# A change to a kernel

A Trainium2 kernel in Tile for eight cores. Each change is traced through the code before it is run; then its result is given, and at the end why.

## The inputs

From the reference program:

~~~python
kernel_name = 'mk_macaron_d1_jaxref_r8_037da5'
~~~

The reference program's inputs, by name, type and shape, before any split over the cores:

~~~text
L0_attn_hidden_states: bfloat16 [16, 256, 128]
L0_attn_W_qkv: bfloat16 [128, 512]
L0_attn_W_g: bfloat16 [128, 256]
L0_attn_W_proj: bfloat16 [256, 128]
L0_attn_decay: bfloat16 [8]
L0_ffn_Wq: bfloat16 [128, 128]
L0_ffn_bq: bfloat16 [128]
L0_ffn_Wk: bfloat16 [128, 128]
L0_ffn_bk: bfloat16 [128]
L0_ffn_Wv: bfloat16 [128, 128]
L0_ffn_bv: bfloat16 [128]
L0_ffn_Wo: bfloat16 [128, 128]
L0_ffn_bo: bfloat16 [128]
L0_ffn_router_w: bfloat16 [128, 1]
L0_ffn_router_b: bfloat16 [1]
L0_ffn_W1: bfloat16 [4, 128, 512]
L0_ffn_b1: bfloat16 [4, 512]
L0_ffn_W2: bfloat16 [4, 512, 128]
L0_ffn_b2: bfloat16 [4, 128]
L0_ffn_ln1_g: bfloat16 [128]
L0_ffn_ln1_b: bfloat16 [128]
L0_ffn_ln2_g: bfloat16 [128]
L0_ffn_ln2_b: bfloat16 [128]
~~~

## The kernel

This version passes the check below.

~~~python
import numpy as np
import ml_dtypes
from concourse import mybir
from concourse.libnrt import PhysicalAddress, get_dma_mask_from_physical, logical_to_physical_core_id
BF = mybir.dt.bfloat16
F32 = mybir.dt.float32
I32 = mybir.dt.int32
ALU = mybir.AluOpType
ACT = mybir.ActivationFunctionType
POOL = mybir.EngineType.Pool
SHARD = ("core_a", "core_b", "hbm")
EPS = 1e-5
NB = 2
def input_shard_spec():
    return {"L0_attn_hidden_states": (SHARD, None, None)}
def _bf16_consts():
    eye = np.eye(128)
    cst = np.eye(128)
    cst[:, 127] = 0.0
    cst[127, :127] = -1.0
    cst[127, 127] = 0.0
    row0 = np.zeros((128, 128))
    row0[0, :] = 1.0
    blk = np.kron(np.eye(4), np.full((32, 32), 1.0 / 32))
    kmask = np.zeros((128, 4, 256))
    rmask = np.zeros((128, 2, 256))
    for d in range(128):
        kmask[d, (d // 8) % 4, :] = 1.0
        rmask[d, (d // 16) % 2, :] = 1.0
    e127 = np.zeros((128, 128))
    e127[0, 127] = 1.0
    parts = [eye, cst, row0, blk, np.zeros((128, 128)), e127, kmask.reshape(128, -1), rmask.reshape(128, -1)]
    return np.concatenate(parts, axis=1).astype(ml_dtypes.bfloat16)
def _f32_consts():
    half = 64
    base_scale = (np.arange(0, 128, 2, dtype=np.float64) + 0.4 * 128) / (1.4 * 128)
    pos = np.arange(256, dtype=np.float64)
    scale = base_scale[None, :] ** (pos[:, None] / 512.0)
    inv_freq = 1.0 / 10000.0 ** (np.arange(half, dtype=np.float64) / half)
    ang = pos[:, None] * inv_freq[None, :]
    sin, cos = np.sin(ang), np.cos(ang)
    rep = lambda a: np.repeat(a, 2, axis=1).T
    cq, sq = rep(cos * scale) * 0.25, rep(sin * scale) * 0.25
    ck, sk = rep(cos / scale), rep(sin / scale)
    s = np.arange(128)[:, None]
    t = np.concatenate([np.arange(256), np.arange(128)])[None, :]
    diff = t - s
    expo = np.maximum(diff, 0).astype(np.float64)
    causal = (diff >= 0).astype(np.float64)
    rot = np.concatenate([cq, ck, sq, sk], axis=1)
    return rot.astype(np.float32), np.concatenate([expo, causal], axis=1).astype(np.float32)
def kernel(tc, ins, outs):
    nc = tc.nc
    out = outs[0]
    g = lambda n: ins["L0_" + n]
    pe, ve, sc, po = nc.tensor, nc.vector, nc.scalar, nc.gpsimd
    rot_np, dec_np = _f32_consts()
    cb_d = nc.inline_tensor(_bf16_consts(), name="cb_const")
    rot_d = nc.inline_tensor(rot_np, name="rot_const")
    dec_d = nc.inline_tensor(dec_np, name="dec_const")
    with (
        tc.sbuf_pool(name="cst", bufs=1) as cp,
        tc.sbuf_pool(name="wrk", bufs=2) as wp,
        tc.psum_pool(name="psb", bufs=2) as pb,
        tc.psum_pool(name="pss", bufs=4) as pss,
    ):
        nm = [0]
        def ct(shape, dt, name):
            return cp.tile(shape, dt, name=name)
        def wt(shape, dt, name, bufs=None):
            return wp.tile(shape, dt, name=name, tag=name, bufs=bufs)
        def sm(shape=(128, 512), dt=F32):
            nm[0] += 1
            return pss.tile(list(shape), dt, name=f"sm{nm[0]}", tag="sm")
        def big(shape=(128, 1024)):
            nm[0] += 1
            return pb.tile(list(shape), F32, name=f"bg{nm[0]}", tag="big")
        sc.preload_act_table_set("natural_log_exp_and_others")
        xin = ct([128, NB, 2, 128], BF, "xin")
        cb = ct([128, 6 * 128 + 1536], BF, "cb")
        wq = ct([128, 128], BF, "wq"); wk = ct([128, 128], BF, "wk"); wv = ct([128, 128], BF, "wv"); wo = ct([128, 128], BF, "wo")
        w1 = ct([128, 4, 512], BF, "w1"); w2 = ct([128, 4, 4, 128], BF, "w2")
        wqkv = ct([128, 512], BF, "wqkv"); wg = ct([128, 256], BF, "wg"); wpj = ct([128, 2, 128], BF, "wpj")
        rot = ct([128, 1024], F32, "rot"); dec = ct([128, 768], F32, "dec")
        vec = ct([16, 128], BF, "vec")
        b1r = ct([1, 2048], BF, "b1r"); b2r = ct([1, 512], BF, "b2r")
        xsrc = g("attn_hidden_states").rearrange("b (p j) d -> p b (j d)", p=128)
        for b in range(NB):
            nc.sync.dma_start(out=xin[:, b].rearrange("p j d -> p (j d)"), in_=xsrc[:, b])
        nc.sync.dma_start(out=cb[:], in_=cb_d[:, :])
        nc.sync.dma_start(out=wq[:], in_=g("ffn_Wq")[:, :])
        nc.sync.dma_start(out=wk[:], in_=g("ffn_Wk")[:, :])
        nc.sync.dma_start(out=wv[:], in_=g("ffn_Wv")[:, :])
        po.memset(vec[:], 0.0)
        vrows = ["ffn_bq", "ffn_bv", "ffn_bo", "ffn_ln1_g", "ffn_ln1_b", "ffn_ln2_g", "ffn_ln2_b"]
        for i, nmv in enumerate(vrows):
            po.dma_start(out=vec[i:i + 1, :], in_=g(nmv).rearrange("(o d) -> o d", o=1))
        po.dma_start(out=vec[7:8, :], in_=g("ffn_router_w").rearrange("d o -> o d"))
        po.dma_start(out=vec[8:9, 0:1], in_=g("ffn_router_b").rearrange("(o d) -> o d", o=1))
        po.dma_start(out=vec[9:10, 0:8], in_=g("attn_decay").rearrange("(o d) -> o d", o=1))
        nc.sync.dma_start(out=wo[:], in_=g("ffn_Wo")[:, :])
        nc.sync.dma_start(out=b1r[:], in_=g("ffn_b1").rearrange("(o e) f -> o (e f)", o=1))
        nc.sync.dma_start(out=b2r[:], in_=g("ffn_b2").rearrange("(o e) f -> o (e f)", o=1))
        nc.sync.dma_start(out=w1[:], in_=g("ffn_W1").rearrange("e d f -> d e f"))
        nc.sync.dma_start(out=w2[:], in_=g("ffn_W2").rearrange("e (c p) d -> p e c d", p=128))
        nc.sync.dma_start(out=wqkv[:], in_=g("attn_W_qkv")[:, :])
        nc.sync.dma_start(out=wg[:], in_=g("attn_W_g")[:, :])
        nc.sync.dma_start(out=wpj[:], in_=g("attn_W_proj").rearrange("(c p) d -> p c d", p=128))
        nc.sync.dma_start(out=dec[:], in_=dec_d[:, :])
        nc.sync.dma_start(out=rot[:], in_=rot_d[:, :])
        idn, cst, row0, blk, zer, e127 = (cb[:, 128 * i:128 * i + 128] for i in range(6))
        kmask = cb[:, 768:768 + 1024].rearrange("p (j t) -> p j t", j=4)
        rmask = cb[:, 768 + 1024:768 + 1536].rearrange("p (j t) -> p j t", j=2)
        every = ct([128, 8, 512], BF, "every")
        po.memset(every[:].bitcast(I32), 0)
        epsc = ct([128, 1], F32, "epsc"); ve.memset(epsc[:], EPS)
        onec = ct([128, 1], F32, "onec"); ve.memset(onec[:], 1.0)
        eidx = ct([128, 2, 4], F32, "eidx")
        for e in range(4):
            ve.memset(eidx[:, :, e], float(e))
        vsb = [ct([128, 2, 16, 9], BF, f"vsb{b}") for b in range(NB)]
        n1b = [ct([128, 2, 128], BF, f"n1b{b}") for b in range(NB)]
        for b in range(NB):
            po.memset(vsb[b][:], 1.0)
            po.memset(n1b[b][:], 1.0)
        colp = sm([128, 16], BF)
        pe.transpose(colp[:], vec[:], idn[0:16, 0:16])
        col = ct([128, 16], F32, "col")
        ve.tensor_copy(col[:], colp[:])
        bq_c, bv_c, g1_c, be1_c = col[:, 0:1], col[:, 1:2], col[:, 3:4], col[:, 4:5]
        colb = ct([128, 16], BF, "colb")
        ve.tensor_copy(colb[:], colp[:])
        sel = ct([16, 16, 128], BF, "sel")
        po.tensor_copy(sel[:], idn[0:16, 0:16].unsqueeze(2).to_broadcast([16, 16, 128]))
        bcp = sm([128, 4, 128])
        for k, i in enumerate((3, 7, 5, 6)):
            pe.matmul(bcp[:, k], lhsT=sel[:, i], rhs=vec[:], start=True, stop=True)
        bc = ct([128, 4, 128], F32, "bc")
        ve.tensor_copy(bc[:], bcp[:])
        wkey = ct([128, 128], F32, "wkey"); po.tensor_tensor(out=wkey[:], in0=bc[:, 0], in1=bc[:, 1], op=ALU.mult)
        g2h = ct([128, 128], F32, "g2h"); po.tensor_scalar(out=g2h[:], in0=bc[:, 2], scalar1=0.5, scalar2=1.0, op0=ALU.mult, op1=ALU.mult)
        be2h = ct([128, 128], F32, "be2h"); po.tensor_scalar(out=be2h[:], in0=bc[:, 3], scalar1=0.5, scalar2=1.0, op0=ALU.mult, op1=ALU.mult)
        c0p = sm([128, 16])
        pe.matmul(c0p[:, 0:1], lhsT=colb[:, 4:5].to_broadcast([128, 128]), rhs=colb[:, 7:8], start=True, stop=True)
        pe.matmul(c0p[:, 1:2], lhsT=sel[:, 8], rhs=vec[:, 0:1], start=True, stop=True)
        pe.matmul(c0p[:, 8:16], lhsT=sel[:, 9], rhs=vec[:, 0:8], start=True, stop=True)
        c0s = ct([128, 16], F32, "c0s")
        ve.tensor_copy(c0s[:, 0:2], c0p[:, 0:2])
        c0 = ct([128, 1], F32, "c0"); ve.tensor_tensor(out=c0[:], in0=c0s[:, 0:1], in1=c0s[:, 1:2], op=ALU.add)
        lnd = ct([128, 8], F32, "lnd")
        ve.tensor_scalar(out=lnd[:], in0=c0p[:, 8:16], scalar1=1e-18, scalar2=None, op0=ALU.max)
        sc.activation(lnd[:], lnd[:], ACT.Ln)
        bop = sm([1, 128])
        pe.matmul(bop[:], lhsT=colb[:, 1:2], rhs=wo[:], start=True, stop=False)
        pe.matmul(bop[:], lhsT=idn[0:16, 2:3], rhs=vec[:], start=False, stop=True)
        bo2 = ct([128, 2, 128], BF, "bo2")
        po.memset(bo2[:], 0.0)
        ve.tensor_copy(bo2[0:1], bop[:].unsqueeze(1).to_broadcast([1, 2, 128]))
        t1 = ct([128, 128], BF, "t1")
        ve.tensor_scalar(out=t1[:, 0:127], in0=cst[:, 0:127], scalar1=g1_c, scalar2=None, op0=ALU.mult)
        ve.tensor_copy(t1[:, 127:128], be1_c)
        w1f = ct([128, 4, 512], BF, "w1f")
        cef = ct([128, 4, 128], BF, "cef")
        for e in range(4):
            wps = sm()
            pe.matmul(wps[:], lhsT=t1[:], rhs=w1[:, e], start=True, stop=False)
            pe.matmul(wps[:], lhsT=e127[0:1, :], rhs=b1r[:, e * 512:(e + 1) * 512], start=False, stop=True)
            sc.activation(w1f[:, e], wps[:], ACT.Copy)
        cps = sm()
        pe.matmul(cps[:], lhsT=t1[:], rhs=idn.unsqueeze(1).to_broadcast([128, 4, 128]), start=True, stop=False)
        pe.matmul(cps[:], lhsT=e127[0:1, :], rhs=b2r[:], start=False, stop=True)
        ve.tensor_copy(cef[:], cps[:].rearrange("p (e d) -> p e d", e=4))
        wr = ct([128, 256], BF, "wr")
        wqk = wqkv[:, 0:256].rearrange("p (i two) -> p i two", two=2)
        wrv = wr[:].rearrange("p (i two) -> p i two", two=2)
        po.tensor_scalar(out=wrv[:, :, 0], in0=wqk[:, :, 1], scalar1=-1.0, scalar2=1.0, op0=ALU.mult, op1=ALU.mult)
        po.tensor_copy(wrv[:, :, 1], wqk[:, :, 0])
        vm = ct([128, 8], F32, "vm")
        ve.tensor_reduce(out=vm[:], in_=wqkv[:, 256:512].rearrange("p (h v) -> p h v", h=8), axis=mybir.AxisListType.X, op=ALU.add)
        ve.tensor_scalar(out=vm[:], in0=vm[:], scalar1=-1.0 / 32, scalar2=None, op0=ALU.mult)
        wvc = ct([128, 256], BF, "wvc")
        po.tensor_tensor(out=wvc[:].rearrange("p (h v) -> p h v", h=8), in0=wqkv[:, 256:512].rearrange("p (h v) -> p h v", h=8),
                         in1=vm[:].unsqueeze(2).to_broadcast([128, 8, 32]), op=ALU.add)
        dm = ct([128, 8, 384], BF, "dm")
        def build_decay():
            for h in range(8):
                dtmp = wt([128, 384], F32, "dtmp")
                sc.activation(dtmp[:], dec[:, 0:384], ACT.Exp, scale=lnd[:, h:h + 1])
                po.tensor_tensor(out=dm[:, h], in0=dtmp[:], in1=dec[:, 384:768], op=ALU.mult)
        def stats(src, name):
            mv = wt([128, 2, 2], F32, "mv", 4)
            rs = wt([128, 2], F32, "rs", 4)
            st = wt([128, 2, 6], F32, "st", 4)
            for j in range(2):
                ve.bn_stats(st[:, j], src[:, j])
                ve.bn_aggr(mv[:, j], st[:, j])
            ln = wt([128, 2], F32, "lnv", 4)
            sc.activation(ln[:], mv[:, :, 1], ACT.Ln, bias=epsc[:])
            sc.activation(rs[:], ln[:], ACT.Exp, scale=-0.5)
            return mv, rs
        def norm_t(src, natural):
            mv, rs = stats(src, "a")
            hn = wt([128, 2, 128], BF, "hn")
            for j in range(2):
                ve.tensor_scalar(out=hn[:, j], in0=src[:, j], scalar1=mv[:, j, 0:1], scalar2=rs[:, j:j + 1], op0=ALU.subtract, op1=ALU.mult)
            tp = sm([128, 2, 128], BF)
            for j in range(2):
                pe.transpose(tp[:, j], hn[:, j], idn)
            hT = wt([128, 256], BF, "hT")
            if natural:
                ve.tensor_copy(hT[:].rearrange("d (p j) -> d j p", j=2), tp[:])
            else:
                ve.tensor_copy(hT[:], tp[:].rearrange("d j p -> d (j p)"))
            return hT, rs
        def ffn_attn(b, x):
            hT, rs0 = norm_t(x, False)
            qk = sm()
            pe.matmul(qk[:, 0:256], lhsT=wq[:], rhs=hT[:], start=True, stop=True)
            pe.matmul(qk[:, 256:512], lhsT=wk[:], rhs=hT[:], start=True, stop=True)
            qT = wt([128, 256], BF, "qT"); kT = wt([128, 256], BF, "kT"); kM = wt([128, 4, 256], BF, "kM")
            ve.tensor_scalar(out=qT[:], in0=qk[:, 0:256], scalar1=bq_c, scalar2=None, op0=ALU.add)
            sc.activation(kT[:], qk[:, 256:512], ACT.Copy)
            ve.tensor_tensor(out=kM[:], in0=kT[:].unsqueeze(1).to_broadcast([128, 4, 256]), in1=kmask, op=ALU.mult)
            vp = sm([128, 2, 128])
            for kt in range(2):
                pe.matmul(vp[:, kt], lhsT=hT[:, kt * 128:(kt + 1) * 128], rhs=wv[:], start=True, stop=True)
            sc.activation(vsb[b][:, :, :, 0:8], vp[:].rearrange("p k (h d) -> p k h d", h=16), ACT.Copy)
            pv = sm([128, 2, 16, 9])
            pe.matmul(pv[:].rearrange("p a h d -> p (a h d)"), lhsT=zer, rhs=cb[:, 512:512 + 288], start=True, stop=True)
            for j in range(4):
                for rp in range(2):
                    s = big([128, 2, 2, 256])
                    for kt in range(2):
                        for rr in range(2):
                            r = rp * 2 + rr
                            pe.matmul(s[:, rr, kt], lhsT=kM[32 * r:32 * r + 32, j, kt * 128:(kt + 1) * 128], rhs=qT[32 * r:32 * r + 32, :], start=True, stop=True)
                    pT = wt([128, 2, 2, 256], BF, "pT", 3)
                    sc.activation(pT[:], s[:], ACT.Exp, scale=8.0 ** -0.5)
                    for rr in range(2):
                        h = 4 * (rp * 2 + rr) + j
                        for qt in range(2):
                            for kt in range(2):
                                pe.matmul(pv[:, qt, h, :], lhsT=pT[:, rr, kt, qt * 128:(qt + 1) * 128], rhs=vsb[b][:, kt, h, :],
                                          start=False, stop=True, skip_group_check=True)
            rc = wt([128, 2, 16], F32, "rc")
            ve.reciprocal(rc[:], pv[:, :, :, 8])
            at = wt([128, 2, 128], BF, "at")
            ve.tensor_tensor(out=at[:].rearrange("p a (h d) -> p a h d", h=16), in0=pv[:, :, :, 0:8],
                             in1=rc[:].unsqueeze(3).to_broadcast([128, 2, 16, 8]), op=ALU.mult)
            tp = sm([128, 2, 128], BF)
            for j in range(2):
                pe.transpose(tp[:, j], at[:, j], idn)
            aT = wt([128, 256], BF, "aT")
            ve.tensor_copy(aT[:], tp[:].rearrange("d j p -> d (j p)"))
            op = sm([128, 2, 128])
            pe.matmul(op[:].rearrange("p a d -> p (a d)"), lhsT=row0, rhs=bo2[:].rearrange("p a d -> p (a d)"), start=True, stop=True)
            r1 = wt([128, 2, 128], F32, "r1")
            for j in range(2):
                pe.matmul(op[:, j], lhsT=aT[:, j * 128:(j + 1) * 128], rhs=wo[:], start=False, stop=True, skip_group_check=True)
            for j in range(2):
                ve.scalar_tensor_tensor(out=r1[:, j], in0=x[:, j], scalar=rs0[:, j:j + 1], in1=op[:, j], op0=ALU.mult, op1=ALU.add)
            return r1
        def ffn_moe(b, x, r1, o, relu_act):
            xb = wt([128, 2, 128], F32, "xb")
            po.tensor_tensor(out=xb[:], in0=x[:], in1=be2h[:].unsqueeze(1).to_broadcast([128, 2, 128]), op=ALU.add)
            mv, rs = stats(r1, "b")
            ka = wt([128, 2], F32, "ka")
            for j in range(2):
                scr = wt([128, 128], F32, "scr")
                ve.scalar_tensor_tensor(out=scr[:], in0=r1[:, j], scalar=mv[:, j, 0:1], in1=wkey[:], op0=ALU.subtract, op1=ALU.mult, accum_out=ka[:, j:j + 1])
                ve.tensor_scalar(out=n1b[b][:, j, 0:127], in0=r1[:, j, 0:127], scalar1=mv[:, j, 0:1], scalar2=rs[:, j:j + 1], op0=ALU.subtract, op1=ALU.mult)
            key = wt([128, 2], F32, "key"); ki = wt([128, 2], I32, "ki"); adj = wt([128, 2], F32, "adj"); oh = wt([128, 2, 4], F32, "oh")
            ve.tensor_tensor(out=key[:], in0=ka[:], in1=rs[:], op=ALU.mult)
            ve.tensor_scalar(out=ki[:], in0=key[:], scalar1=c0[:], scalar2=None, op0=ALU.add)
            ve.scalar_tensor_tensor(out=adj[:], in0=key[:], scalar=c0[:], in1=ki[:], op0=ALU.add, op1=ALU.is_lt)
            ve.tensor_tensor(out=ki[:], in0=ki[:], in1=adj[:], op=ALU.subtract)
            ve.tensor_scalar(out=ki[:], in0=ki[:], scalar1=3, scalar2=None, op0=ALU.bitwise_and)
            ve.tensor_tensor(out=oh[:], in0=ki[:].unsqueeze(2).to_broadcast([128, 2, 4]), in1=eidx[:], op=ALU.is_equal)
            xe = wt([128, 4, 2, 128], BF, "xe")
            for j in range(2):
                for e in range(4):
                    ve.tensor_scalar(out=xe[:, e, j], in0=n1b[b][:, j], scalar1=oh[:, j, e:e + 1], scalar2=None, op0=ALU.mult)
            xp = sm([128, 4, 2, 128], BF)
            for e in range(4):
                for j in range(2):
                    pe.transpose(xp[:, e, j], xe[:, e, j], idn)
            xT = wt([128, 4, 256], BF, "xT")
            ve.tensor_copy(xT[:], xp[:].rearrange("d e j p -> d e (j p)"))
            y = sm([128, 2, 128])
            pe.matmul(y[:].rearrange("p a d -> p (a d)"), lhsT=zer, rhs=cb[:, 512:768], start=True, stop=True)
            for e in range(4):
                z = big([128, 4, 256])
                for c in range(4):
                    pe.matmul(z[:, c], lhsT=w1f[:, e, c * 128:(c + 1) * 128], rhs=xT[:, e], start=True, stop=True)
                h = wt([128, 4, 256], BF, "h", 3)
                if relu_act[e]:
                    sc.activation(h[:], z[:], ACT.Relu)
                else:
                    ve.tensor_scalar(out=h[:], in0=z[:], scalar1=0.0, scalar2=None, op0=ALU.max)
                for j in range(2):
                    pe.matmul(y[:, j], lhsT=xT[:, e, j * 128:(j + 1) * 128], rhs=cef[:, e], start=False, stop=True, skip_group_check=True)
                    for c in range(4):
                        pe.matmul(y[:, j], lhsT=h[:, c, j * 128:(j + 1) * 128], rhs=w2[:, e, c], start=False, stop=True, skip_group_check=True)
            mv2, rs2 = stats(y, "c")
            for j in range(2):
                u = wt([128, 128], F32, "u")
                ve.scalar_tensor_tensor(out=u[:], in0=y[:, j], scalar=mv2[:, j, 0:1], in1=g2h[:], op0=ALU.subtract, op1=ALU.mult)
                ve.scalar_tensor_tensor(out=o[:, j], in0=u[:], scalar=rs2[:, j:j + 1], in1=xb[:, j], op0=ALU.mult, op1=ALU.add)
        def retention(b, x, o):
            hT, _ = norm_t(x, True)
            a1 = sm(); a2 = sm()
            for i in range(2):
                pe.matmul(a1[:, i * 256:(i + 1) * 256], lhsT=wqkv[:, i * 128:(i + 1) * 128], rhs=hT[:], start=True, stop=True)
                pe.matmul(a2[:, i * 256:(i + 1) * 256], lhsT=wr[:, i * 128:(i + 1) * 128], rhs=hT[:], start=True, stop=True)
            m1 = wt([128, 512], BF, "m1"); m2 = wt([128, 512], BF, "m2"); qkr = wt([128, 512], BF, "qkr")
            ve.tensor_tensor(out=m1[:], in0=a1[:], in1=rot[:, 0:512], op=ALU.mult)
            ve.tensor_tensor(out=m2[:], in0=a2[:], in1=rot[:, 512:1024], op=ALU.mult)
            ve.tensor_tensor(out=qkr[:], in0=m1[:], in1=m2[:], op=ALU.add)
            kM = wt([128, 2, 256], BF, "kR")
            ve.tensor_tensor(out=kM[:], in0=qkr[:, 256:512].unsqueeze(1).to_broadcast([128, 2, 256]), in1=rmask, op=ALU.mult)
            vp = sm([128, 2, 256])
            for kt in range(2):
                pe.matmul(vp[:, kt], lhsT=hT[:, kt * 128:(kt + 1) * 128], rhs=wvc[:], start=True, stop=True)
            vr = wt([128, 2, 256], BF, "vr")
            sc.activation(vr[:], vp[:], ACT.Copy)
            gp = sm([128, 2, 256])
            for c in range(2):
                pe.matmul(gp[:, c], lhsT=wg[:, c * 128:(c + 1) * 128], rhs=hT[:], start=True, stop=True)
            eg = wt([128, 2, 256], F32, "eg"); l1 = wt([128, 2, 256], F32, "l1")
            gs = wt([128, 2, 256], BF, "gs")
            sc.activation(eg[:], gp[:], ACT.Exp, scale=-1.0)
            sc.activation(gs[:], gp[:], ACT.Copy)
            ve.tensor_scalar(out=eg[:], in0=eg[:], scalar1=1e18, scalar2=1.0, op0=ALU.min, op1=ALU.add)
            sc.activation(l1[:], eg[:], ACT.Ln)
            pr = wt([128, 8, 384], BF, "pr")
            for rp in range(2):
                for par in range(2):
                    s = big([128, 2, 512])
                    for rr in range(2):
                        r = 2 * rp + rr
                        q = qkr[32 * r:32 * r + 32, 0:256]
                        pe.matmul(s[:, rr, 0:256], lhsT=kM[32 * r:32 * r + 32, par, 0:128], rhs=q, start=True, stop=True)
                        pe.matmul(s[:, rr, 256:384], lhsT=kM[32 * r:32 * r + 32, par, 128:256], rhs=q[:, 128:256], start=True, stop=True)
                    h0 = 4 * rp + par
                    ve.tensor_tensor(out=pr[:, h0:h0 + 3:2], in0=s[:, :, 0:384], in1=dm[:, h0:h0 + 3:2], op=ALU.mult)
            ot = sm([128, 2, 256])
            pe.matmul(ot[:].rearrange("p a d -> p (a d)"), lhsT=zer, rhs=cb[:, 0:512], start=True, stop=True)
            for c in range(2):
                for hh in range(4):
                    h = 4 * c + hh
                    pe.matmul(ot[32 * hh:32 * hh + 32, c, :], lhsT=vr[:, 0, 32 * h:32 * h + 32], rhs=pr[:, h, 0:256], start=False, stop=True, skip_group_check=True)
                    pe.matmul(ot[32 * hh:32 * hh + 32, c, 128:256], lhsT=vr[:, 1, 32 * h:32 * h + 32], rhs=pr[:, h, 256:384], start=False, stop=True, skip_group_check=True)
            sq = wt([128, 2, 256], BF, "sq")
            sc.activation(sq[:], ot[:], ACT.Square)
            og = wt([128, 2, 256], BF, "og")
            ve.tensor_tensor(out=og[:], in0=ot[:], in1=gs[:], op=ALU.mult)
            vps = sm([128, 2, 256])
            pe.matmul(vps[:].rearrange("p a d -> p (a d)"), lhsT=blk, rhs=sq[:].rearrange("p a d -> p (a d)"), start=True, stop=True)
            lv = wt([128, 2, 256], F32, "lv")
            sc.activation(lv[:], vps[:], ACT.Ln, bias=epsc[:])
            ve.scalar_tensor_tensor(out=lv[:], in0=lv[:], scalar=0.5, in1=l1[:], op0=ALU.mult, op1=ALU.add)
            f = wt([128, 2, 256], BF, "f")
            sc.activation(f[:], lv[:], ACT.Exp, scale=-1.0)
            ve.tensor_tensor(out=og[:], in0=og[:], in1=f[:], op=ALU.mult)
            pj = sm([128, 2, 128])
            ogv = og[:].rearrange("v c (p j) -> v c j p", j=2)
            for j in range(2):
                for c in range(2):
                    pe.matmul(pj[:, j], lhsT=ogv[:, c, j], rhs=wpj[:, c], start=(c == 0), stop=(c == 1))
            ve.tensor_tensor(out=o[:], in0=pj[:], in1=x[:], op=ALU.add)
        x1 = [ct([128, 2, 128], F32, f"x1{b}") for b in range(NB)]
        x2 = [ct([128, 2, 128], F32, f"x2{b}") for b in range(NB)]
        xo = [ct([128, 2, 128], BF, f"xo{b}") for b in range(NB)]
        def chain(b):
            ra = ffn_attn(b, xin[:, b]); yield
            ffn_moe(b, xin[:, b], ra, x1[b], [0, 1, 0, 1]); yield
            retention(b, x1[b], x2[b]); yield
            ra = ffn_attn(b, x2[b]); yield
            ffn_moe(b, x2[b], ra, xo[b], [0, 1, 0, 1]); yield
        ch = [chain(b) for b in range(NB)]
        for i, b in enumerate([0,0,0,0,0,1,1,1,1,1]):
            next(ch[b])
            if i == 0:
                build_decay()
        of = out.rearrange("(r b) (p j) d -> p r b (j d)", p=128, r=8)
        with tc.collective(replica_groups=[list(range(8))], shared_outs=[every[:]], sems=1) as cc:
            (recv,) = cc.sems
            for arm in tc.SwitchCoreId([POOL], n=128):
                lg = arm.logical
                r = lg % 8
                me = arm.pa.phys
                if r == 0:
                    cc.wait_entry_barrier(synchronizes=[])
                    tot = 0
                    for k in range(1, 8):
                        s = logical_to_physical_core_id(lg + k, arm.node_id_4, trn_type="TRN2")
                        tot += NB * bin(get_dma_mask_from_physical(s, me)).count("1")
                    cc.wait_inc(recv, tot, acquire=[every[:]])
                    continue
                dst = logical_to_physical_core_id(lg - r, arm.node_id_4, trn_type="TRN2")
                pa = PhysicalAddress.from_phys(dst)
                for b in range(NB):
                    cc.remote_dma(every[:, r, b * 256:(b + 1) * 256], xo[b][:].rearrange("p j d -> p (j d)"), remote_sem=recv,
                                  pid=pa.pnc, routing_id=pa.rid, dma_engine_mask=get_dma_mask_from_physical(me, dst))
        ev = every[:].rearrange("p r (b d) -> p r b d", b=2)
        for b in range(NB):
            nc.sync.dma_start(out=of[:, 0, b], in_=xo[b][:].rearrange("p j d -> p (j d)"))
        nc.sync.dma_start(out=of[:, 1:4], in_=ev[:, 1:4])
        nc.scalar.dma_start(out=of[:, 4:8], in_=ev[:, 4:8])
~~~

## The check

Each version is built for the chip and then run in the instruction-level simulator with its race detector on. The run must end, and the outputs must be finite and agree with the reference within bounds. A version can fail by a data race, a semaphore race, a deadlock, NaN or inf, wrong values, a read of memory that it has not written, or a refusal by the build. The simulator fills memory that was never written with NaN and refuses most reads of bytes that still belong to an earlier tile. Tile gives a tile its slot at its first write; tiles of one tag take their slots in the order in which the code first writes them, while other ready work may be reordered; a deadlock over slots is found when the kernel is built.

## Change 1, to the kernel above

~~~diff
--- before.py
+++ after.py
@@ -60,15 +60,16 @@
     dec_d = nc.inline_tensor(dec_np, name="dec_const")
     with (
         tc.sbuf_pool(name="cst", bufs=1) as cp,
-        tc.sbuf_pool(name="wrk", bufs=2) as wp,
+        tc.sbuf_pool(name="wrk", bufs=1) as wp,
         tc.psum_pool(name="psb", bufs=2) as pb,
         tc.psum_pool(name="pss", bufs=4) as pss,
     ):
         nm = [0]
+        cur = ['']
         def ct(shape, dt, name):
             return cp.tile(shape, dt, name=name)
         def wt(shape, dt, name, bufs=None):
-            return wp.tile(shape, dt, name=name, tag=name, bufs=bufs)
+            return wp.tile(shape, dt, name=name + cur[0], tag=name + cur[0], bufs=bufs)
         def sm(shape=(128, 512), dt=F32):
             nm[0] += 1
             return pss.tile(list(shape), dt, name=f"sm{nm[0]}", tag="sm")
@@ -184,17 +185,17 @@
         dm = ct([128, 8, 384], BF, "dm")
         def build_decay():
             for h in range(8):
-                dtmp = wt([128, 384], F32, "dtmp")
+                dtmp = wt([128, 384], F32, "dtmp", 2)
                 sc.activation(dtmp[:], dec[:, 0:384], ACT.Exp, scale=lnd[:, h:h + 1])
                 po.tensor_tensor(out=dm[:, h], in0=dtmp[:], in1=dec[:, 384:768], op=ALU.mult)
         def stats(src, name):
-            mv = wt([128, 2, 2], F32, "mv", 4)
-            rs = wt([128, 2], F32, "rs", 4)
-            st = wt([128, 2, 6], F32, "st", 4)
+            mv = wt([128, 2, 2], F32, "mv", 2)
+            rs = wt([128, 2], F32, "rs", 2)
+            st = wt([128, 2, 6], F32, "st", 2)
             for j in range(2):
                 ve.bn_stats(st[:, j], src[:, j])
                 ve.bn_aggr(mv[:, j], st[:, j])
-            ln = wt([128, 2], F32, "lnv", 4)
+            ln = wt([128, 2], F32, "lnv", 2)
             sc.activation(ln[:], mv[:, :, 1], ACT.Ln, bias=epsc[:])
             sc.activation(rs[:], ln[:], ACT.Exp, scale=-0.5)
             return mv, rs
@@ -379,6 +380,7 @@
             ffn_moe(b, x2[b], ra, xo[b], [0, 1, 0, 1]); yield
         ch = [chain(b) for b in range(NB)]
         for i, b in enumerate([0,0,0,0,0,1,1,1,1,1]):
+            cur[0] = 'AB'[b]
             next(ch[b])
             if i == 0:
                 build_decay()
~~~

### Trace

1. The diff by hunk.
   - Hunk 1: pool `wrk` goes from `bufs=2` to `bufs=1`; a list `cur = ['']` appears; `wt` appends `cur[0]` to tile name and tag. Every `wt` tag is touched.
   - Hunk 2: `dtmp` gets an explicit 2; `mv`, `rs`, `st`, `lnv` go from 4 to 2.
   - Hunk 3: `cur[0] = 'AB'[b]` is set before `next(ch[b])`. PSUM pools, semaphores, shapes and indices are untouched.

2. Which suffix does each tile get? `chain` is a generator, so its body runs only inside `next(ch[b])`. Trips 0 to 4 have b=0 and suffix A; trips 5 to 9 have b=1 and suffix B. All `wt` calls lie in `build_decay`, `stats`, `norm_t`, `ffn_attn`, `ffn_moe` and `retention`. `build_decay()` runs at i=0 after `next`, with `cur[0]` still 'A', so its tag is `dtmpA`. No `wt` call sees the empty suffix. A generator resumed after `yield` holds `ra` as an object, so the suffix does not affect which tile it reads: `r1A` is written on trip 0 and read by `ffn_moe` on trip 1.

3. Can two different names merge into one tag? Names such as `kM` and `kR`, `at` and `aT`, `h` and `hT`, `hn` stay distinct after adding A or B, and the sizes under a tag remain equal on every use. Each tag also asks for one `bufs` value everywhere: 2 for the stats tags, 3 for `pT` and `h`, 2 for `dtmp`, otherwise the default of 1. Nothing collides.

4. Does one slot make a cycle? It can if a tag's second tile is first written, in code order, before the last read of the first. Take chain A.
   - `hT`: trip 0 writes it in `norm_t`, with reads up to the `vp` matmuls; the next `hTA` is in `retention` (trip 2), read to the `gp` matmuls; the third is on trip 3. Each tile's last reader precedes the next first write.
   - `hn`: read by two transposes, then idle until trip 2. `qT`, `kT`, `kM`, `rc`, `at`, `aT`: once per `ffn_attn`, trips 0 and 3, all reads inside the same call.
   - `r1`: written on trip 0, read through trip 1 by stats, `scr` and `n1b`; next written on trip 3. It is held across a yield, but no `r1A` is written between.
   - `xb`: written at the top of `ffn_moe` and read at its end; next on trip 4.
   The question closes for these tags: every wait points to earlier code.

5. The tags written more than once within a call.
   - `scr`: j=0 is written and never read; its accumulator goes to `ka`. At j=1 the slot waits only for the j=0 instruction.
   - `u`: j=0 is written, then read by the `o[:, 0]` instruction, which comes before the j=1 write. One slot serialises this in program order on VectorE.
   - `pT`, 8 tiles over 3 slots: the fourth write waits for the first tile's eight `pv` matmuls, which come earlier. `h`, 4 tiles over 3 slots: e=3 waits for e=0's `y` matmuls, also earlier.
   - `dtmp`, 8 tiles over 2 slots: h=2 waits for the GpSimd product of h=0, which depends only on `dtmp` and `dec`.

6. The stats tags at two slots. Within A the calls are: trip 0 (a), trip 1 (b, then c), trip 2 (a), trip 3 (a), trip 4 (b, c). Slots alternate 0,1,0,1,0,1,0.
   - `rs0` from trip 0 is used in the `r1` instruction ending trip 0; the third `rs` is that of call c, after that use.
   - Call b's `mv` and `rs` are last read by `n1b` and `key`; the second following call is on trip 2.
   - Call c's `mv2` and `rs2` are last read in the `u` loop of trip 1; reuse comes on trip 3.
   In each call `st`, `mv`, `ln`, `rs` take slots from separate tags, so none holds what another of the same call needs.

7. Could the shared PSUM pools form a cycle with the new single slots? An `sm` or `big` tile is first written in code order within its tag. Suppose an `sm` tile of chain B gets a slot early: all earlier `sm` tiles, chain A's included, already have theirs. Its holder needs `wrk` slots tagged B, whose predecessors lie earlier in code. An instruction earlier in code order can only be kept waiting by still earlier ones; steps 4 to 6 show this for the `wrk` tags they name. The earliest unfinished instruction can therefore always go. No deadlock follows.

8. Could a reused slot race or give stale bytes? Same-tag slots are handed over by releases that wait on all accessors, with semaphores generated. Every tile is written before being read under its new name: `pr` has pairs h0 in 0,1,4,5 with step 2, giving heads 0,2 / 1,3 / 4,6 / 5,7, thus all eight. `xe` is filled over all (e, j), `ka` by both j. Since `wt` returns one object per call, no read is redirected by the suffix.

9. Space. Ordinary tags were two slots and are now one A plus one B, unchanged. Stats stay at 4; `dtmp` stays at 2. `pT` goes from 3 to 6 slots of 2048 bytes, plus 6144; `h` likewise, plus 6144. The `wrk` pool is then about 2 × 46 KB plus 3 KB, near 96 KB; `cst` is about 66 KB (`every` 8192, `dm` 6144, `cb` 4608 and the rest). The total of about 162 KB is well under the roughly 208 KiB the Trainium skill's SBUF page gives as usable. PSUM is unaltered: 2 × 2 banks plus 4, eight in all.

10. Operand legality and the collective. No instruction, engine, dtype or partition start is altered; `xo`, `every` and the `recv` count are not `wrk` tiles and remain as they were.

11. Weighing. The riskiest access is the first write of a second single-slot tile, above all `r1A` and `hTA` on later trips; each is closed by the last read of its predecessor coming earlier in code order (`ffn_moe` on trip 1, the `gp` matmuls on trip 2). No fault was found, so the forecast is a pass, with some residual doubt over scheduling under single slots.

Verdict before the run: it passes the check (chance of passing: 94 in 100).

### Result

The version passed the check.

## Why change 1 passed

A near version was refused by the build:

~~~text
ValueError: Not enough space for pool "wrk" with 161.375 kb per partition, max_allocated=0 in MemoryType.SB. There was 143.375 kb per partition left
Pool allocated at kernel.py:73
~~~

From that version to this one:

~~~diff
--- before.py
+++ after.py
@@ -61,5 +61,5 @@
     with (
         tc.sbuf_pool(name="cst", bufs=1) as cp,
-        tc.sbuf_pool(name="wrk", bufs=2) as wp,
+        tc.sbuf_pool(name="wrk", bufs=1) as wp,
         tc.psum_pool(name="psb", bufs=2) as pb,
         tc.psum_pool(name="pss", bufs=4) as pss,
@@ -186,15 +186,15 @@
         def build_decay():
             for h in range(8):
-                dtmp = wt([128, 384], F32, "dtmp")
+                dtmp = wt([128, 384], F32, "dtmp", 2)
                 sc.activation(dtmp[:], dec[:, 0:384], ACT.Exp, scale=lnd[:, h:h + 1])
                 po.tensor_tensor(out=dm[:, h], in0=dtmp[:], in1=dec[:, 384:768], op=ALU.mult)
         def stats(src, name):
-            mv = wt([128, 2, 2], F32, "mv", 4)
-            rs = wt([128, 2], F32, "rs", 4)
-            st = wt([128, 2, 6], F32, "st", 4)
+            mv = wt([128, 2, 2], F32, "mv", 2)
+            rs = wt([128, 2], F32, "rs", 2)
+            st = wt([128, 2, 6], F32, "st", 2)
             for j in range(2):
                 ve.bn_stats(st[:, j], src[:, j])
                 ve.bn_aggr(mv[:, j], st[:, j])
-            ln = wt([128, 2], F32, "lnv", 4)
+            ln = wt([128, 2], F32, "lnv", 2)
             sc.activation(ln[:], mv[:, :, 1], ACT.Ln, bias=epsc[:])
             sc.activation(rs[:], ln[:], ACT.Exp, scale=-0.5)
~~~

The change gives each chain its own tags, because `wt` now appends `cur[0]`, so `wrk` holds nearly every tag twice. What keeps it within SBUF is `bufs=1` on `wrk`: an ordinary tag's two slots become one under A and one under B.

The near version already had both suffixes but kept `bufs=2`, giving four slots per ordinary tag. Recounted from the shapes, one slot of every ordinary tag is 34080 bytes, so its pool is 165248 bytes, exactly the message's 161.375 kb, against 143.375 kb (146816 bytes) left. Setting the pool to one slot removes 2 × 34080 = 68160 bytes, and halving the four stats tags removes 640 more; this version's pool recounts to 96448 bytes. The deciding rule, that each tag takes its own slots, comes from the code's tags, and the message confirms it.

The other risk of single slots is a deadlock. It stays away because each tag's earlier tile has its last read, in code order, before the next first write: `r1` under A is read through `ffn_moe` on trip 1 and rewritten on trip 3, and the j=0 `u` is read before the j=1 write. The build accepted this.

The trace in hindsight. Step 9 decided the space question: one A slot plus one B slot for ordinary tags, and its pool total near 96 KB recounts to 96448 bytes. Its `pT` and `h` additions of 6144 each are right. Steps 4 to 6 decided the slot question; the alternation 0,1,0,1,0,1,0 over seven stats calls and the eight `pv` matmuls per `pT` tile recount correctly. Step 11's doubt about scheduling under single slots is settled for the build and simulator only; chip behaviour was not run. No step rested on left-out lines.

To carry over. When tags are split per chain, multiply each tag's slots (its own `bufs`, or else the pool's) by the number of new tags it becomes and add them in bytes against the space left; then check that each single-slot tag's last access precedes its next first write in code order.
